# A change to a kernel

A Trainium2 kernel in raw Bass. Each change is traced through the code before it is run; then its result is given, and at the end why.

## The inputs

The reference program's inputs, by name, type and shape:

~~~text
x: float32 [32, 32, 512]
cond_128: float32 [32, 128]
fside_S_0: float32 [32]
L0_cond_weight: float32 [32, 8, 9]
L0_cond_c_weight: float32 [32, 128]
L0_ffn_w_gate: float32 [8, 170, 64]
L0_ffn_w_up: float32 [8, 170, 64]
L0_ffn_w_down: float32 [8, 64, 170]
L1_cond_W0: float32 [128, 128]
L1_cond_b0: float32 [128]
L1_cond_W1: float32 [128, 128]
L1_cond_b1: float32 [128]
L1_cond_W2: float32 [128, 8]
L1_cond_b2: float32 [8]
L1_cond_weight: float32 [8, 32, 32, 1]
L1_cond_bias_k: float32 [8, 32]
L1_ffn_gate_w: float32 [32, 512]
L1_ffn_expert_w: float32 [32, 512, 512]
L1_ffn_expert_b: float32 [32, 512]
~~~

## The kernel

This version passes the check below. Parts that the changes do not touch are left out, as marked.

~~~python
import concourse.bass as bass
from concourse import mybir
from contextlib import ExitStack
F32 = mybir.dt.float32
F32R = mybir.dt.float32r
BF16 = mybir.dt.bfloat16
I32 = mybir.dt.int32
U32 = mybir.dt.uint32
ALU = mybir.AluOpType
ACT = mybir.ActivationFunctionType
AX = mybir.AxisListType
P = 128
NB, CH, D = 32, 32, 512
TOK = NB * CH
NT = TOK // P
NPT = P // CH
R = D // P
TAPS = 9
QW = P + 2
OCT = 8
IN8, HID8, OUT8 = D // OCT, 170, D // OCT
OB = P // OCT
HC = -(-HID8 // OB)
HALF = TOK // 2
TPH = NT // 2
BW = HC * IN8
KC = 8
E = 32
DC = D // P
U = 8
NW = 2 * U
EARLY, MIDDLE = 3, 12
LAG = 5
XU = 2
G0 = E // U - 1
CHUNKS = TOK // P
XMAX = 16
PADROW = 1 << 20
C_ID, C_IO, C_MK, C_TRI, C_THR, C_ONE = 0, 128, 160, 164, 196, 204
CF_W = C_ONE + P
B_UP, B_ONE = 0, P
CB_W = 2 * P
GROUPS = {
# ... lines 44 to 47 left out
NETS, MIX, KEPT = (sum(w for _, w in GROUPS[g]) for g in ("nets", "mix", "kept"))
def split(ap, group):
    out, at = [], 0
    for _, w in GROUPS[group]:
        out.append(ap[:, at:at + w])
        at += w
    return out
def build_adaln_ffn(nc, a):
    ctx = ExitStack()
    with ctx:
        def dram(name, shape, dt):
            return nc.dram_tensor(name, shape, dt, kind="Internal").ap()
# ... lines 60 to 63 left out
        def region(size):
            at = cur[0]
            cur[0] += -(-size // 32) * 32
            assert cur[0] <= nc.sbuf_usable_end, (cur[0], nc.sbuf_usable_end)
            return at
        def put(name, shape, dt, at):
            return nc.alloc_sbuf_tensor_at(name, shape, dt, offset=at)
        def own(name, shape, dt):
            n = 4 if dt != BF16 else 2
            for s in shape[1:]:
                n *= s
            return put(name, shape, dt, region(n))
        class Cursor:
            def __init__(self, at, size):
                self.at, self.end = at, at + size
            def put(self, name, shape, dt):
                n = 4 if dt != BF16 else 2
                for s in shape[1:]:
                    n *= s
                t = put(name, shape, dt, self.at)
                self.at += -(-n // 32) * 32
                assert self.at <= self.end, name
                return t
        MB = R * HC * P * 4
        YB = R * TOK * 4
# ... lines 89 to 99 left out
        acc = own("acc", [P, NT, D], F32)
# ... lines 101 to 103 left out
        combT = put("combT", [E, NT, P], F32, r_t)
# ... lines 105 to 135 left out
        cbf, gwt, rec = split(kept[:], "kept")
        cbf = cbf.bitcast(BF16)
        gwt = gwt.rearrange("p (c e) -> p c e", e=E)
        rec = rec.bitcast(I32).rearrange("p (j k w) -> p j k w", k=2, w=4)
        eb = own("eb", [E, D], F32)
        bd = own("bd", [P, NT, P], F32)
        rect = own("rect", [P, U, 4], I32)
        amat = own("amat", [P, NT, E], BF16)
        att = own("att", [NB, KC], F32)
        sm = own("sm", [NB, 4], F32)
# ... lines 146 to 152 left out
        mx = own("mx", [P, 8], F32)
        ix = own("ix", [P, 8], U32)
        oh = own("oh", [P, 2, E], F32)
        gap_th = own("gap_th", [P, 2], F32)
        gap, th = gap_th[:, 0:1], gap_th[:, 1:2]
        comb = own("comb", [P, NT, E], F32)
        junk = own("junk", [P, E], F32)
        sidf = own("sidf", [P, 2], F32)
        sid = own("sid", [P, NT, 2], I32)
        counts = own("counts", [E, 2], F32)
        cnt, incl = counts[:, 0:1], counts[:, 1:2]
        more = own("more", [E, 1], F32)
        before = own("before", [E, XMAX], F32)
        lst = own("lst", [1, 2 * XMAX + 1 + XMAX], F32)
        todo = own("todo", [1, 2 * XMAX + 1], I32)
        bank = [ctx.enter_context(nc.psum_tensor(f"bank{i}", [P, 512], F32)) for i in range(8)]
        CONV = bank[0:2]
        CBB = bank[2:4]
        PG, PU = bank[2:4], bank[5:7]
        PD = (bank[4], bank[7])
        G, UU, DN = bank[0:2], bank[2:4], bank[5:7]
        BY, BT = bank[4], bank[7]
        EBB = DN
        XT, RS = bank[0:2], bank[2:4]
        def LG(j):
            return DN[0] if j == TPH - 1 else G[0]
        def PS(j):
            return DN[0] if j in (TPH - 2, TPH - 1) else UU[0]
        def sem(name):
            return ctx.enter_context(nc.semaphore(name))
        wc_in, cf_in, nets_in, mix_in, sel_in, kept_in, eb_in, base_in = (
            sem(s) for s in ("wc_in", "cf_in", "nets_in", "mix_in", "sel_in", "kept_in", "eb_in", "base_in"))
        XPG = (0, 1, 2, 4, 8)
        xp_in = [sem(f"xp_in{g}") for g in range(len(XPG) - 1)]
        acc_in = sem("acc_in")
        pads_in = sem("pads_in")
        w_in = [sem(f"w_in{b}") for b in range(NW)]
        dve_chain, act_chain = sem("dve_chain"), sem("act_chain")
        ctx_mm, diag_done, cb_mm, cb_done = (sem(s) for s in ("ctx_mm", "diag_done", "cb_mm", "cb_done"))
        h1_mm, h1_done, h2_mm, h2_done = (sem(s) for s in ("h1_mm", "h1_done", "h2_mm", "h2_done"))
        att_mm, att_max, att_exp, att_done = (sem(s) for s in ("att_mm", "att_max", "att_exp", "att_done"))
        attx_mm, attx_done, mix_done = (sem(s) for s in ("attx_mm", "attx_done", "mix_done"))
        asum_done, scale_mm, tern_done = (sem(s) for s in ("asum_done", "scale_mm", "tern_done"))
        pg_mm, pg_done, pu_mm, pu_done, pd_mm, pd_done = (sem(s) for s in ("pg_mm", "pg_done", "pu_mm", "pu_done", "pd_mm", "pd_done"))
        conv_mm, convt_done, y0hi_done, y0lo_done = (sem(s) for s in ("conv_mm", "convt_done", "y0hi_done", "y0lo_done"))
        g_mm, u_mm, silu_done, h_done, hhi_done, hlo_done = (sem(s) for s in ("g_mm", "u_mm", "silu_done", "h_done", "hhi_done", "hlo_done"))
        d_mm, acc_done = sem("d_mm"), sem("acc_done")
        y_mm, y_done, yt_mm, yt_done, lg_mm = (sem(s) for s in ("y_mm", "y_done", "yt_mm", "yt_done", "lg_mm"))
        y_stored = [sem(f"y_stored{i}") for i in range(2)]
        gap_done, th_done, choice_done, pos_mm, slots_done, combt_done, eb_mm, acc2_done = (
            sem(s) for s in ("gap_done", "th_done", "choice_done", "pos_mm", "slots_done", "combt_done", "eb_mm", "acc2_done"))
        recs_out = sem("recs_out")
        combt_mm = sem("combt_mm")
        cnt_mm, more_done, incl_mm, before_done, list_mm, todo_done = (
            sem(s) for s in ("cnt_mm", "more_done", "incl_mm", "before_done", "list_mm", "todo_done"))
        rec_in = [sem(f"rec_in{b}") for b in range(U)]
        yg_in = [sem(f"yg_in{b}") for b in range(U)]
        res_out = sem("res_out")
        yg_zero, pool_steps, sp_steps = sem("yg_zero"), sem("pool_steps"), sem("sp_steps")
        xt_mm, xt_done, r_mm, res_done = (sem(s) for s in ("xt_mm", "xt_done", "r_mm", "res_done"))
        out_base = sem("out_base")
        ident = cf[:, C_ID:C_ID + P]
        iota = cf[:, C_IO:C_IO + E]
        bmask = cf[:, C_MK:C_MK + NPT]
        ones = cf[:, C_ONE:C_ONE + P]
        block = ctx.enter_context(nc.Block())
        TABLES = 2 * OCT
        BATCHES = [(g, b) for g in range(2, NT) for b in range(NPT)]
        def batches_by(i):
            return min(len(BATCHES), (i + 1) * len(BATCHES) // (TABLES - 1))
        CONV_BESIDE = {i // 2: BATCHES[batches_by(i) - 1][0] if BATCHES[batches_by(i) - 1][1] == NPT - 1 else BATCHES[batches_by(i) - 1][0] - 1
                       for i in range(TABLES) if batches_by(i) // NPT > batches_by(i - 1) // NPT}
        @block.sync
        def _(sp):
            sp.dma_start(wc[:], a["wc"]).then_inc(wc_in, 16)
            for n, (g0, g1) in enumerate(zip(XPG, XPG[1:])):
                sp.dma_start(xp[:, NPT * g0:NPT * g1], a["xp"][:, NPT * g0:NPT * g1]).then_inc(xp_in[n], 16)
                if n == 0:
                    sp.dma_start(base[:], a["base"]).then_inc(base_in, 16)
            sp.dma_start(sel[:], a["sel"]).then_inc(sel_in, 16)
            sp.dma_start(kept[:], a["kept"]).then_inc(kept_in, 16)
            sp.dma_start(eb[:], a["eb"]).then_inc(eb_in, 16)
            sp.dma_start(acc[:], a["x"].rearrange("(j p) d -> p j d", p=P)).then_inc(acc_in, 16)
            sp.dma_start(slots.rearrange("(c p e) w -> p c (e w)", p=P, e=E),
                         a["pads"].unsqueeze(1).to_broadcast([P, CHUNKS + 1, 4 * E])).then_inc(pads_in, 16)
            def load_w(e, b):
                for h_ in range(2):
                    sp.dma_start(wbuf[b][:, 2 * h_:2 * h_ + 2],
                                 a["w"][bass.ds(e, 1), :, 2 * h_:2 * h_ + 2].rearrange("a p c d -> p (a c) d")).then_inc(w_in[b], 16)
            def load_rec(chunk, e, b):
                sp.dma_start(rect[:, b], slots_v[bass.ds(chunk, 1), :, bass.ds(e, 1), :].rearrange("c p e w -> (c p) (e w)")).then_inc(rec_in[b], 16)
# ... lines 244 to 247 left out
            def store_y(j):
                sp.wait_ge(y_done, j + 1)
                sp.dma_start(y_tab[P * j:P * (j + 1)], yv[:, j % 2]).then_inc(y_stored[j % 2], 16)
            for j in range(NT):
# ... lines 252 to 262 left out
            for j in range(NT):
                sp.wait_ge(acc2_done, j + 1)
                sp.dma_start(a["out"][P * j:P * (j + 1)], acc[:, j]).then_inc(out_base, 16)
            sp.dma_start(a["out"][TOK:TOK + P], acc[:, 0]).then_inc(out_base, 16)
            for t in range(MIDDLE, NW):
                load_w(t, t)
# ... lines 269 to 299 left out
        def _(pool):
            for g in range(NT):
                pool.wait_ge(y0hi_done, g + 1)
                nc.gpsimd.tensor_tensor(y0lo[:, :, P * g:P * (g + 1)], convt[:, g % 2], y0hi[:, :, P * g:P * (g + 1)].bitcast(F32), ALU.subtract).then_inc(y0lo_done, 1)
            pool.wait_ge(pads_in, 16)
            pool.wait_ge(kept_in, 16)
            for j in range(NT):
                if j == NT - 2:
                    pool.wait_ge(d_mm, NT)
                    for b in range(U):
                        nc.gpsimd.memset(yg[b][:], 0.0).then_inc(yg_zero, 1)
                    pool.wait_ge(yg_zero, U)
                pool.wait_ge(slots_done, j + 1)
                for k in range(2):
                    pool.indirect_dma_start(out=slots, out_offset=bass.IndirectOffsetOnAxis(ap=sid[:, j, k:k + 1], axis=0),
                                            in_=rec[:, j, k], in_offset=None).then_inc(recs_out, 16)
            for i in range(2):
                pool.wait_ge(y_stored[i], NT // 2 * 16)
            last_token, last_row = pool.to_reg(TOK - 1), pool.to_reg(TOK + P - 1)
            def gather(n, b, used=None):
                pool.wait_ge(rec_in[b], n * 16)
                if used is not None:
                    pool.wait_ge(xt_mm, used)
                pool.sem_inc(pool_steps, 1)
                pool.indirect_dma_start(out=yg[b][:], out_offset=None, in_=y_tab,
                                        in_offset=bass.IndirectOffsetOnAxis(ap=rect[:, b, 0:1].bitcast(U32), axis=0),
                                        bounds_check=last_token, oob_is_err=False).then_inc(yg_in[b], 16)
            def scatter(t, b):
                pool.wait_ge(res_done, t + 1)
                if not (isinstance(t, int) and t == 0):
                    pool.wait_ge(res_out, t * 16)
                pool.sem_inc(pool_steps, 1)
                pool.indirect_dma_start(out=a["out"], out_offset=bass.IndirectOffsetOnAxis(ap=rect[:, b, 1:2].bitcast(U32), axis=0),
                                        in_=res[b][:], in_offset=None, compute_op=ALU.add,
                                        bounds_check=last_row).then_inc(res_out, 16)
            for t in range(U):
                gather(1, t)
                if t == LAG:
                    pool.wait_ge(out_base, 16 * (NT + 1))
                if t >= LAG:
                    scatter(t - LAG, t - LAG)
            with pool.Fori(0, G0) as g:
                for u in range(U):
                    gather(g + 2, u, g * U + (u + 1))
                    scatter(g * U + (U + u - LAG), (u - LAG) % U)
            for u in range(XU):
                gather(G0 + 2, u, E + u - U + 1)
                scatter(E + u - LAG, (u - LAG) % U)
            for t in range(E + XU - LAG, E + XU):
                scatter(t, t % U)
            pool.wait_ge(todo_done, 1)
            bodies = pool.value_load(todo[0:1, 2 * XMAX:2 * XMAX + 1], min_val=0, max_val=XMAX // XU - 1)
            with pool.If(bodies > 0):
                with pool.Fori(1, bodies + 1) as g:
                    for u in range(XU):
                        gather(g + (G0 + 2), u, g * XU + (E + u - XU + 1))
                    for u in range(XU):
                        scatter(g * XU + (E + u), u)
        @block.scalar
        def _(act):
            chain = [0]
            def link(ins):
                chain[0] += 1
                ins.then_inc(act_chain, 1)
                act.wait_ge(act_chain, chain[0])
            act.dma_start(nets[:], a["nets"]).then_inc(nets_in, 16)
            act.dma_start(cf[:], a["cf"]).then_inc(cf_in, 16)
# ... lines 367 to 372 left out
            for hm, bcol, h, hd in ((h1_mm, 0, h1, h1_done), (h2_mm, 1, h2, h2_done)):
                act.wait_ge(hm, 1)
                nc.scalar.activation(h[:], BY[:, NB * bcol:NB * (bcol + 1)], ACT.Gelu, bias=b01[:, bcol:bcol + 1]).then_inc(hd, 1)
                if bcol == 0:
                    act.wait_ge(cb_mm, 1)
                    for h_ in range(2):
                        nc.scalar.activation(cb[:].rearrange("p n c -> p (n c)")[:, 512 * h_:512 * (h_ + 1)], CBB[h_][:], ACT.Copy).then_inc(cb_done, 1)
            def conv_hi(g):
                act.wait_ge(convt_done, g + 1)
                nc.scalar.activation(y0hi[:, :, P * g:P * (g + 1)], convt[:, g % 2], ACT.Copy).then_inc(y0hi_done, 1)
            def gate_table(k):
                act.wait_ge(pg_mm, k + 1)
                for h_ in range(2):
                    v = nc.scalar.activation(mg[:, 2 * h_:2 * h_ + 2, :, OB * k:OB * (k + 1)],
                                             PG[h_][:, 0:BW // 2].rearrange("p (r c o) -> p r c o", r=2, o=OB), ACT.Copy)
                v.then_inc(pg_done, 1)
            def down_table(k):
                act.wait_ge(pd_mm, k + 1)
                for h_, (c0, c1) in enumerate(((0, 6), (6, HC))):
                    v = nc.scalar.activation(md[:, c0:c1, OUT8 * k:OUT8 * (k + 1)],
                                             PD[h_][:, 0:(c1 - c0) * OUT8].rearrange("p (c o) -> p c o", o=OUT8), ACT.Copy)
                v.then_inc(pd_done, 1)
            conv_hi(0)
            for g in range(NT):
# ... lines 397 to 401 left out
                if g == 1:
                    act.wait_ge(att_max, 1)
                    nc.scalar.activation(att[:], BY[0:NB, 64:64 + KC], ACT.Exp, bias=sm[:, 1:2], accum_out=sm[:, 2:3]).then_inc(att_exp, 1)
                if g == 4:
                    act.wait_ge(attx_mm, 1)
                    nc.scalar.activation(attx[:].rearrange("p g k -> p (g k)"), BT[:, 64:64 + NT * KC], ACT.Copy).then_inc(attx_done, 1)
            def silu(n):
                act.wait_ge(g_mm, n + 1)
                if n >= 2:
                    act.wait_ge(h_done, n - 1)
                nc.scalar.activation(stmp[:, n % 2], G[n % 2][:], ACT.Silu, scale=wsc[:, 0:1]).then_inc(silu_done, 1)
            def hid_hi(n):
                act.wait_ge(h_done, n + 1)
                nc.scalar.activation(hhi[:, n % HC], htmp[:, n % 2], ACT.Copy).then_inc(hhi_done, 1)
            def y_evac(j):
                act.wait_ge(y_mm, j + 1)
                if j == 0:
                    act.wait_ge(y0lo_done, NT)
                if j >= 2:
                    act.wait_ge(y_stored[j % 2], j // 2 * 16)
                    act.wait_ge(yt_mm, j - 1)
                nc.scalar.activation(yv[:, j % 2], BY[:], ACT.Identity, bias=aggb[:, j:j + 1]).then_inc(y_done, 1)
            def yt_evac(j):
                act.wait_ge(yt_mm, j + 1)
                if j >= 1:
                    act.wait_ge(lg_mm, j)
                nc.scalar.activation(yT[:].rearrange("p c t -> p (c t)"), BT[:], ACT.Copy).then_inc(yt_done, 1)
            def weight_tanh(j):
                act.wait_ge(gap_done, j + 1)
                nc.scalar.activation(th, gap, ACT.Tanh, scale=0.5).then_inc(th_done, 1)
            act.wait_ge(tern_done, 3)
            for half in range(2):
                for c in range(HC):
                    n = half * HC + c
                    if half == 0 and 1 <= c <= OCT:
                        down_table(c - 1)
                    silu(n)
                    if c >= 1:
                        hid_hi(n - 1)
                    if half == 1:
                        if c == 0:
                            y_evac(TPH - 1)
                        if c == 3:
                            yt_evac(TPH - 1)
                        if c == 6:
                            weight_tanh(TPH - 1)
                hid_hi(half * HC + HC - 1)
                for t in range(1, TPH):
                    j = half * TPH + t
                    y_evac(j - 1)
                    if t >= 2:
                        weight_tanh(j - 2)
                    yt_evac(j - 1)
                if half == 0:
                    weight_tanh(TPH - 2)
            weight_tanh(NT - 2)
            y_evac(NT - 1)
            yt_evac(NT - 1)
            weight_tanh(NT - 1)
            def evac(t, n, b, scattered=None):
                act.wait_ge(rec_in[b], n * 16)
                act.wait_ge(r_mm, t + 1)
                if scattered is not None:
                    act.wait_ge(res_out, scattered)
                nc.scalar.activation(res[b][:], RS[b % 2][:], ACT.Copy, scale=rect[:, b, 2:3].bitcast(F32)).then_inc(res_done, 1)
            for t in range(U):
                evac(t, 1, t)
            with act.Fori(0, G0) as g:
                for u in range(U):
                    evac(g * U + (U + u), g + 2, u, g * (16 * U) + 16 * (u + 1))
            for u in range(XU):
                evac(E + u, G0 + 2, u, 16 * (E + u - U + 1))
            act.wait_ge(todo_done, 1)
            bodies = act.value_load(todo[0:1, 2 * XMAX:2 * XMAX + 1], min_val=0, max_val=XMAX // XU - 1)
            with act.If(bodies > 0):
                with act.Fori(1, bodies + 1) as g:
                    for u in range(XU):
                        evac(g * XU + (E + u), g + (G0 + 2), u, g * (16 * XU) + 16 * (E + u - XU + 1))
        @block.vector
        def _(dve):
            chain = [0]
            def link(ins):
                chain[0] += 1
                ins.then_inc(dve_chain, 1)
                dve.wait_ge(dve_chain, chain[0])
            dve.wait_ge(cf_in, 16)
            dve.wait_ge(ctx_mm, 1)
            nc.vector.tensor_tensor(diag[:], BT[0:NB, 0:CH].unsqueeze(1).to_broadcast([NB, NB, CH]),
                                    ident[0:NB, 0:NB].unsqueeze(2).to_broadcast([NB, NB, CH]), ALU.mult).then_inc(diag_done, 1)
            dve.wait_ge(scale_mm, 1)
            nc.vector.tensor_scalar(wsc[:], BT[:, 32:35], 1.0 / (OCT * HID8 * IN8), None, ALU.mult).then_inc(dve_chain, 1)
            chain[0] += 1
            dve.wait_ge(dve_chain, chain[0])
            nc.vector.tensor_scalar(thr[:], wsc[:], 0.5, None, ALU.mult).then_inc(dve_chain, 1)
            nc.vector.tensor_scalar(nthr[:], wsc[:], -0.5, None, ALU.mult).then_inc(dve_chain, 1)
            nc.vector.tensor_tensor(sud[:], wsc[:, 1:2], wsc[:, 2:3], ALU.mult).then_inc(dve_chain, 1)
            chain[0] += 3
            dve.wait_ge(dve_chain, chain[0])
            def quantize(m):
                link(nc.vector.tensor_scalar(low[:], base[:, m], nthr[:, m:m + 1], None, ALU.is_lt))
                nc.vector.scalar_tensor_tensor(tern[:, m], base[:, m], thr[:, m:m + 1], low[:], ALU.is_gt, ALU.subtract).then_inc(tern_done, 1)
                dve.wait_ge(tern_done, m + 1)
            def conv_evac(g):
                dve.wait_ge(conv_mm, g + 1)
                if g == 0:
                    dve.wait_ge(cb_done, 2)
                if g >= 2:
                    dve.wait_ge(y0hi_done, g - 1)
                    dve.wait_ge(y0lo_done, g - 1)
                nc.vector.tensor_tensor(convt[:, g % 2].rearrange("p r (n c) -> p r n c", c=CH),
                                        CONV[g % 2][:].rearrange("p (n r c) -> p r n c", n=NPT, c=CH),
                                        cb[:, NPT * g:NPT * (g + 1)].unsqueeze(1).to_broadcast([P, R, NPT, CH]), ALU.add).then_inc(convt_done, 1)
            def up_table(k):
                dve.wait_ge(pu_mm, k + 1)
                for h_ in range(2):
                    v = nc.vector.tensor_copy(mu[:, 2 * h_:2 * h_ + 2, :, OB * k:OB * (k + 1)],
                                              PU[h_][:, 0:BW // 2].rearrange("p (r c o) -> p r c o", r=2, o=OB))
                v.then_inc(pu_done, 1)
            def mixed_kernel(t):
                link(nc.vector.tensor_tensor(prod[:], wrep, attx[:, t].unsqueeze(1).to_broadcast([P, CH, KC]), ALU.mult))
                link(nc.vector.tensor_reduce(aggt[:], prod[:], AX.X, ALU.add))
                nc.vector.tensor_tensor(bd[:, t].rearrange("p (b o) -> p b o", b=NPT),
                                        aggt[:].unsqueeze(1).to_broadcast([P, NPT, CH]),
                                        bmask.unsqueeze(2).to_broadcast([P, NPT, CH]), ALU.mult).then_inc(mix_done, 1)
                dve.wait_ge(mix_done, t + 1)
            quantize(0)
# ... lines 528 to 530 left out
            for g in range(NT):
# ... lines 532 to 536 left out
                if g == 1:
                    dve.wait_ge(att_mm, 1)
                    link(nc.vector.reduce_max(sm[:, 0:1], BY[0:NB, 64:64 + KC], axis=AX.X))
                    nc.vector.tensor_scalar(sm[:, 1:2], sm[:, 0:1], -1.0, None, ALU.mult).then_inc(att_max, 1)
                if g == 2:
                    dve.wait_ge(att_exp, 1)
                    link(nc.vector.reciprocal(sm[:, 3:4], sm[:, 2:3]))
                    nc.vector.tensor_scalar(att[:], att[:], sm[:, 3:4], None, ALU.mult).then_inc(att_done, 1)
                if g == NT - 1:
                    dve.wait_ge(attx_done, 1)
                    dve.wait_ge(mix_in, 16)
                    link(nc.vector.tensor_tensor(prod[:, 0:NT, :], attx[:], bkr.unsqueeze(1).to_broadcast([P, NT, KC]), ALU.mult))
                    link(nc.vector.tensor_reduce(aggb[:], prod[:, 0:NT, :], AX.X, ALU.add))
            def hidden(n):
                dve.wait_ge(silu_done, n + 1)
                dve.wait_ge(u_mm, n + 1)
                if n >= 2:
                    dve.wait_ge(hhi_done, n - 1)
                    dve.wait_ge(hlo_done, n - 1)
                nc.vector.tensor_tensor(htmp[:, n % 2], UU[n % 2][:], stmp[:, n % 2], ALU.mult).then_inc(h_done, 1)
            def hid_lo(n):
                dve.wait_ge(hhi_done, n + 1)
                nc.vector.tensor_tensor(hlo[:, n % HC], htmp[:, n % 2], hhi[:, n % HC].bitcast(F32), ALU.subtract).then_inc(hlo_done, 1)
            def acc_evac(j):
                if j == 0:
                    dve.wait_ge(acc_in, 16)
                dve.wait_ge(d_mm, j + 1)
                nc.vector.scalar_tensor_tensor(acc[:, j], DN[j % 2][:], sud[:, 0:1], acc[:, j], ALU.mult, ALU.add).then_inc(acc_done, 1)
            def choose(j):
                dve.wait_ge(lg_mm, j + 1)
                link(nc.vector.max(mx[:], LG(j)[:, 0:E]))
                nc.vector.tensor_tensor(gap, mx[:, 0:1], mx[:, 1:2], ALU.subtract).then_inc(gap_done, 1)
                link(nc.vector.max_index(ix[:], mx[:], LG(j)[:, 0:E]))
                for k in range(2):
                    link(nc.vector.tensor_scalar(oh[:, k], iota, ix[:, k:k + 1], None, ALU.is_equal))
                link(nc.vector.tensor_tensor(amat[:, j], oh[:, 0], oh[:, 1], ALU.add))
            def weigh(j):
                dve.wait_ge(th_done, j + 1)
                for k, s in ((0, 0.5), (1, -0.5)):
                    link(nc.vector.tensor_scalar(rec[:, j, k, 2:3].bitcast(F32), th, s, 0.5, ALU.mult, ALU.add))
                link(nc.vector.tensor_scalar(comb[:, j], oh[:, 0], rec[:, j, 0, 2:3].bitcast(F32), None, ALU.mult))
                nc.vector.scalar_tensor_tensor(comb[:, j], oh[:, 1], rec[:, j, 1, 2:3].bitcast(F32), comb[:, j], ALU.mult, ALU.add).then_inc(choice_done, 1)
            def place(j):
                dve.wait_ge(pos_mm, j + 1)
                link(nc.vector.scalar_tensor_tensor(lg[:], PS(j)[:, E:2 * E], float(E), iota, ALU.mult, ALU.add))
                for k in range(2):
                    link(nc.vector.scalar_tensor_tensor(junk[:], iota, ix[:, k:k + 1], lg[:], ALU.is_equal, ALU.mult, accum_out=sidf[:, k:k + 1]))
                nc.vector.tensor_copy(sid[:, j], sidf[:]).then_inc(slots_done, 1)
                dve.wait_ge(slots_done, j + 1)
            def add_bias(j):
                dve.wait_ge(eb_mm, j + 1)
                nc.vector.tensor_tensor(acc[:, j], acc[:, j], EBB[j % 2][:], ALU.add).then_inc(acc2_done, 1)
            dve.wait_ge(kept_in, 16)
            for half in range(2):
                for c in range(HC):
                    n = half * HC + c
                    hidden(n)
                    if c >= 1:
                        hid_lo(n - 1)
                    if half == 0 and 1 <= c <= NT:
                        mixed_kernel(c - 1)
                    if half == 1:
                        if c == 2:
                            place(TPH - 2)
# ... lines 601 to 604 left out
                        if c == 8:
                            place(TPH - 1)
                hid_lo(half * HC + HC - 1)
                for t in range(TPH):
                    j = half * TPH + t
                    if t >= 2:
                        choose(j - 2)
                        weigh(j - 2)
                        place(j - 2)
                    if j == NT - 1:
                        choose(j - 1)
                    acc_evac(j)
                if half == 0:
                    choose(TPH - 2)
                    weigh(TPH - 2)
            weigh(NT - 2)
            place(NT - 2)
            choose(NT - 1)
            weigh(NT - 1)
            place(NT - 1)
            for h_, bk in enumerate((BY, BT)):
                dve.wait_ge(combt_mm, h_ + 1)
                nc.vector.tensor_copy(combT[:, TPH * h_:TPH * (h_ + 1)].rearrange("e j t -> e (j t)"), bk[0:E, :]).then_inc(combt_done, 1)
            for j in range(NT):
                add_bias(j)
            def xt_evac(i, u, first=False):
                dve.wait_ge(xt_mm, i + 1)
                if not first:
                    dve.wait_ge(r_mm, i - 1)
                nc.vector.tensor_copy(xT[u % 2][:].rearrange("p c t -> p (c t)"), XT[u % 2][:]).then_inc(xt_done, 1)
            xt_evac(0, 0, True)
            xt_evac(1, 1, True)
            dve.wait_ge(cnt_mm, 1)
            link(nc.vector.tensor_copy(cnt, BY[0:E, 0:1]))
            nc.vector.tensor_scalar(junk[0:E, 0:8], cf[0:E, C_THR:C_THR + 8], cnt, 0.0, ALU.is_lt, ALU.add, accum_out=more[:]).then_inc(more_done, 1)
            dve.wait_ge(incl_mm, 1)
            link(nc.vector.tensor_copy(incl, BY[0:E, 0:1]))
            nc.vector.tensor_scalar(before[:], iota[0:E, 0:XMAX], incl, None, ALU.is_ge).then_inc(before_done, 1)
            dve.wait_ge(list_mm, 1)
            ends = lst[:, 2 * XMAX + 1:]
            link(nc.vector.tensor_copy(lst[:, 0:2 * XMAX + 1], BY[0:1, 0:2 * XMAX + 1]))
            link(nc.vector.tensor_scalar(ends, lst[:, 0:XMAX], float(E), None, ALU.is_ge))
            link(nc.vector.tensor_tensor(lst[:, 0:XMAX], lst[:, 0:XMAX], ends, ALU.subtract))
            link(nc.vector.scalar_tensor_tensor(lst[:, XMAX:2 * XMAX], iota[0:1, 0:XMAX], 1.0, lst[:, XMAX:2 * XMAX], ALU.add, ALU.subtract))
            link(nc.vector.scalar_tensor_tensor(junk[0:1, 0:XMAX], ends, float(CHUNKS), lst[:, XMAX:2 * XMAX], ALU.mult, ALU.max))
            link(nc.vector.tensor_copy(lst[:, XMAX:2 * XMAX], junk[0:1, 0:XMAX]))
            link(nc.vector.tensor_scalar(junk[0:1, 0:XMAX // XU - 1], cf[0:1, C_IO + XU:C_IO + XMAX:XU], lst[:, 2 * XMAX:2 * XMAX + 1], 0.0, ALU.is_lt, ALU.add,
                                         accum_out=lg[0:1, 0:1]))
            nc.vector.tensor_copy(todo[:, 2 * XMAX:2 * XMAX + 1], lg[0:1, 0:1]).then_inc(dve_chain, 1)
            chain[0] += 1
            link(nc.vector.tensor_copy(todo[:, 0:2 * XMAX], lst[:, 0:2 * XMAX]))
            nc.vector.engine_nop().then_inc(todo_done, 1)
            for t in range(2, U):
# ... lines 658 to 669 left out
        def _(pe):
            mm = nc.tensor.matmul
            def conv(g, b):
                if b == 0 and g in XPG:
                    pe.wait_ge(xp_in[XPG.index(g)], 16)
                if b == 0 and g >= 2:
                    pe.wait_ge(convt_done, g - 1)
                for s in range(3):
                    v = mm(CONV[g % 2][:, P * b:P * (b + 1)], xp[:, NPT * g + b, s:s + P], wc[:, s], start=(s == 0), stop=(s == 2))
                if b == NPT - 1:
                    v.then_inc(conv_mm, 1)
            def table(k, m, banks, made, used):
                if k >= 1:
                    pe.wait_ge(used, k)
                cut = BW // 2 if m < 2 else 6 * OUT8
                for h_, (c0, c1) in enumerate(((0, cut), (cut, BW))):
                    v = mm(banks[h_][:, 0:c1 - c0], perm[:, k], tern[:, m, c0:c1], start=True, stop=True)
                v.then_inc(made, 1)
# ... lines 688 to 692 left out
            mm(BT[0:NB, 0:CH], cond, cwt, start=True, stop=False)
            mm(BT[0:NB, 0:CH], ones[0:1, 0:NB], rows[0:1, 0:CH], start=False, stop=True).then_inc(ctx_mm, 1)
            mm(BY[:, 0:NB], w0s, cond, start=True, stop=True).then_inc(h1_mm, 1)
            for b in range(NPT):
                conv(1, b)
            pe.wait_ge(diag_done, 1)
            pe.wait_ge(asum_done, 3)
            mm(BT[:, 32:35], ones, asum[:], start=True, stop=True).then_inc(scale_mm, 1)
            for h_ in range(2):
                v = mm(CBB[h_][:], ones[0:NB, :], diag[:].rearrange("b n c -> b (n c)")[:, 512 * h_:512 * (h_ + 1)], start=True, stop=True)
            v.then_inc(cb_mm, 1)
            pe.wait_ge(h1_done, 1)
            mm(BY[:, NB:2 * NB], w1s, h1[:], start=True, stop=True).then_inc(h2_mm, 1)
            pe.wait_ge(cb_done, 2)
            pe.wait_ge(mix_in, 16)
            for g in range(OCT):
# ... lines 709 to 714 left out
                if g == 0:
                    pe.wait_ge(h2_done, 1)
                    mm(BY[0:NB, 64:64 + KC], h2[:], w2s, start=True, stop=False)
                    mm(BY[0:NB, 64:64 + KC], ones[0:1, 0:NB], rows[0:1, CH:CH + KC], start=False, stop=True).then_inc(att_mm, 1)
                if g == 3:
                    pe.wait_ge(sel_in, 16)
                    pe.wait_ge(att_done, 1)
                    for t in range(NT):
                        v = mm(BT[:, 64 + KC * t:64 + KC * (t + 1)], sel[:, t], att[:], start=True, stop=True)
                    v.then_inc(attx_mm, 1)
            pe.wait_ge(convt_done, NT)
            pe.wait_ge(pg_done, OCT)
            pe.wait_ge(pu_done, OCT)
            def hidden(n, half):
                c = n % HC
                if n % HC == 0:
                    pe.wait_ge(y0hi_done, (half + 1) * TPH)
                    pe.wait_ge(y0lo_done, (half + 1) * TPH)
                for banks, tab, used, made in ((G, mg, silu_done, g_mm), (UU, mu, h_done, u_mm)):
                    if n >= 2:
                        pe.wait_ge(used, n - 1)
                    for r in range(R):
                        for part, y in enumerate((y0hi, y0lo)):
                            v = mm(banks[n % 2][:], tab[:, r, c], y[:, r, HALF * half:HALF * (half + 1)],
                                   start=(r == 0 and part == 0), stop=(r == R - 1 and part == 1))
                    v.then_inc(made, 1)
            def y(j):
                pe.wait_ge(acc_done, j + 1)
                if j >= 1:
                    pe.wait_ge(y_done, j)
                mm(BY[:], bd[:, j], acc[:, j], start=True, stop=True).then_inc(y_mm, 1)
            def yt(j):
                pe.wait_ge(y_done, j + 1)
                if j >= 1:
                    pe.wait_ge(yt_done, j)
                for c in range(DC):
                    v = nc.tensor.transpose(BT[:, P * c:P * (c + 1)], yv[:, j % 2, P * c:P * (c + 1)], ident)
                v.then_inc(yt_mm, 1)
            def logits(j):
                pe.wait_ge(yt_done, j + 1)
                if j >= 1:
                    pe.wait_ge(choice_done, j)
                if j == TPH - 1:
                    pe.wait_ge(slots_done, j)
                for c in range(DC):
                    v = mm(LG(j)[:, 0:E], yT[:, c], gwt[:, c], start=(c == 0), stop=(c == DC - 1))
                v.then_inc(lg_mm, 1)
            def positions(j):
                pe.wait_ge(choice_done, j + 1)
                if j >= 1:
                    pe.wait_ge(slots_done, j)
                for t in range(j):
                    mm(PS(j)[:, E:2 * E], cbf[:, B_ONE:B_ONE + P], amat[:, t], start=(t == 0), stop=False)
                mm(PS(j)[:, E:2 * E], cbf[:, B_UP:B_UP + P], amat[:, j], start=(j == 0), stop=True).then_inc(pos_mm, 1)
            def bias(j):
                if j >= 2:
                    pe.wait_ge(acc2_done, j - 1)
                mm(EBB[j % 2][:], combT[:, j], eb[:], start=True, stop=True).then_inc(eb_mm, 1)
            L = TPH - 1
            beside_hidden = {0: (y, L), 1: (positions, L - 1), 2: (yt, L), 4: (logits, L), 7: (positions, L)}
            def beside_down(j):
                t = j % TPH
                return {**({1: (y, j - 1), 4: (yt, j - 1), 8: (logits, j - 1)} if t >= 1 else {}),
                        **({6: (positions, j - 2)} if t >= 2 else {})}
            def down(j):
                half, t = divmod(j, TPH)
                if j >= 2:
                    pe.wait_ge(acc_done, j - 1)
                if j == TPH:
                    pe.wait_ge(slots_done, TPH)
                steps = beside_down(j)
                for c in range(HC):
                    if t == 0:
                        pe.wait_ge(hhi_done, half * HC + c + 1)
                        pe.wait_ge(hlo_done, half * HC + c + 1)
                    for part, h in enumerate((hhi, hlo)):
                        v = mm(DN[j % 2][:], h[:, c, P * t:P * (t + 1)], md[:, c], start=(c == 0 and part == 0), stop=(c == HC - 1 and part == 1))
                    if c == HC - 1:
                        v.then_inc(d_mm, 1)
                    if c in steps:
                        step, tile = steps[c]
                        step(tile)
            for half in range(2):
                for c in range(HC):
                    if half == 1 and c == 1:
                        pe.wait_ge(choice_done, TPH - 1)
                    hidden(half * HC + c, half)
                    if half == 0 and c < OCT:
                        if c == 0:
                            pe.wait_ge(attx_done, 1)
                            pe.wait_ge(tern_done, 3)
                        table(c, 2, PD, pd_mm, pd_done)
                    if half == 1 and c in beside_hidden:
                        step, tile = beside_hidden[c]
                        step(tile)
                pe.wait_ge(pd_done, OCT)
                for t in range(TPH):
                    down(half * TPH + t)
            y(NT - 1)
            yt(NT - 1)
            positions(NT - 2)
            logits(NT - 1)
            positions(NT - 1)
            pe.wait_ge(y_done, NT)
            pe.wait_ge(yt_done, NT)
            for h_, bk in enumerate((BY, BT)):
                for t in range(TPH):
                    v = nc.tensor.transpose(bk[0:E, P * t:P * (t + 1)], comb[:, TPH * h_ + t], ident)
                v.then_inc(combt_mm, 1)
            pe.wait_ge(eb_in, 16)
            for j in range(NT):
                if j % TPH == 0:
                    pe.wait_ge(combt_done, j // TPH + 1)
                bias(j)
            def transposes(t, n, b, first=False):
                pe.wait_ge(yg_in[b], n * 16)
                if not first:
                    pe.wait_ge(xt_done, t - 1)
                for c in range(DC):
                    v = nc.tensor.transpose(XT[b % 2][:, P * c:P * (c + 1)], yg[b][:, P * c:P * (c + 1)], ident)
                v.then_inc(xt_mm, 1)
            def product(t, n, b, first=False):
                pe.wait_ge(xt_done, t + 1)
                pe.wait_ge(w_in[b], n * 32)
                if not first:
                    pe.wait_ge(res_done, t - 1)
                for c in range(DC):
                    v = mm(RS[b % 2][:], xT[b % 2][:, c], wbuf[b][:, c], start=(c == 0), stop=(c == DC - 1))
                v.then_inc(r_mm, 1)
            transposes(0, 1, 0, True)
            for j in range(NT):
                v = mm(BY[0:E, 0:1], amat[:, j], cbf[:, B_ONE:B_ONE + 1], start=(j == 0), stop=(j == NT - 1))
            v.then_inc(cnt_mm, 1)
            transposes(1, 1, 1, True)
            product(0, 1, 0, True)
            pe.wait_ge(more_done, 1)
            mm(BY[0:E, 0:1], cf[0:E, C_TRI:C_TRI + E], more[:], start=True, stop=True).then_inc(incl_mm, 1)
            pe.wait_ge(before_done, 1)
            mm(BY[0:1, 0:XMAX], ones[0:E, 0:1], before[:], start=True, stop=True)
            mm(BY[0:1, XMAX:2 * XMAX], more[:], before[:], start=True, stop=True)
            mm(BY[0:1, 2 * XMAX:2 * XMAX + 1], more[:], ones[0:E, 0:1], start=True, stop=True).then_inc(list_mm, 1)
            for t in range(2, U):
                transposes(t, 1, t)
# ... lines 858 to 879 left out
def layouts(i):
# ... lines 881 to 900 left out
    def hidden_pad(w, axis):
        shape = list(w.shape)
        shape[axis] = HC * OB
        p = np.zeros(shape, f)
        p[tuple(slice(0, n) for n in w.shape)] = w
        return p
# ... lines 907 to 918 left out
    o["wrep"] = np.tile(i["L1_cond_weight"][..., 0].transpose(2, 1, 0), (NPT, 1, 1))
    o["bkr"] = np.tile(i["L1_cond_bias_k"].T, (NPT, 1))
# ... lines 921 to 923 left out
    def bf16_bits(v):
        return (np.ascontiguousarray(v).view(np.uint32) >> 16).astype(np.uint16).reshape(P, -1).view(f)
# ... lines 926 to 929 left out
    S = np.zeros((OCT, OCT, OCT), f)
    S[0, 0, 0] = 1
    for n in range(1, OCT):
        S[0, n, n] = S[n, 0, n] = 1
        S[n, n, 0] = -1
# ... lines 935 to 956 left out
    rec = np.zeros((P, NT, 2, 4), np.int32)
# ... lines 958 to 968 left out
def kernel(**inputs):
    import numpy as np
    import concourse.bacc as bacc
    from concourse.bass_utils import run_bass_kernel_spmd
    arrays = layouts({k: np.asarray(v) for k, v in inputs.items()})
    nc = bacc.Bacc("TRN2", target_bir_lowering=False, num_devices=1)
    a = {k: nc.dram_tensor(f"in_{k}", v.shape, mybir.dt.from_np(v.dtype), kind="ExternalInput").ap() for k, v in arrays.items()}
    a["out"] = nc.dram_tensor("out", (TOK + P, D), F32, kind="ExternalOutput").ap()
    build_adaln_ffn(nc, a)
    r = run_bass_kernel_spmd(nc, [{f"in_{k}": v for k, v in arrays.items()}], core_ids=[0])
    return r.results[0]["out"][0:TOK].reshape(NB, CH, D)
~~~

## The check

Each version is built for the chip and then run in the instruction-level simulator with its race detector on. The run must end, and the outputs must be finite and agree with the reference within bounds. A version can fail by a data race, a semaphore race, a deadlock, NaN or inf, wrong values, a read of memory that it has not written, or a refusal by the build. The simulator fills memory that was never written with NaN and refuses most reads of bytes that still belong to an earlier tile. The race detector takes semaphore waits and drains, with what follows from them, as order. Queue order serves between TensorE's matmuls and transposes, except in the row-tile case below; on another engine it does not order a compute instruction's write after an earlier compute instruction's read, whatever the distance. It also counts as data races, when nothing orders them, two engines on one PSUM bank and 32-partition quadrant, reads included; two matmuls from different row tiles of one tiling mode into one bank and quadrant; and two Pool instructions in which different Q7 cores both read or both write the same 16 partitions, the cores being counted from each operand's start partition. A wait on an engine's compute instruction covers its earlier compute instructions. Most reads of SBUF or PSUM bytes last written under another tensor's name are refused, padding included.

## Change 1, to the kernel above

~~~diff
--- before.py
+++ after.py
@@ -172,7 +172,7 @@
         PD = (bank[4], bank[7])
         G, UU, DN = bank[0:2], bank[2:4], bank[5:7]
         BY, BT = bank[4], bank[7]
-        EBB = DN
+        EBB = (DN[0], G[1], UU[1], DN[1])
         XT, RS = bank[0:2], bank[2:4]
         def LG(j):
             return DN[0] if j == TPH - 1 else G[0]
@@ -202,7 +202,7 @@
         gap_done, th_done, choice_done, pos_mm, slots_done, combt_done, eb_mm, acc2_done = (
             sem(s) for s in ("gap_done", "th_done", "choice_done", "pos_mm", "slots_done", "combt_done", "eb_mm", "acc2_done"))
         recs_out = sem("recs_out")
-        combt_mm = sem("combt_mm")
+        combt_mm, amat_done = sem("combt_mm"), sem("amat_done")
         cnt_mm, more_done, incl_mm, before_done, list_mm, todo_done = (
             sem(s) for s in ("cnt_mm", "more_done", "incl_mm", "before_done", "list_mm", "todo_done"))
         rec_in = [sem(f"rec_in{b}") for b in range(U)]
@@ -426,6 +426,12 @@
                 if j >= 1:
                     act.wait_ge(lg_mm, j)
                 nc.scalar.activation(yT[:].rearrange("p c t -> p (c t)"), BT[:], ACT.Copy).then_inc(yt_done, 1)
+            def combt_evac(half):
+                act.wait_ge(combt_mm, half + 1)
+                if half == 0:
+                    act.wait_ge(hlo_done, 2 * HC)
+                nc.scalar.activation(combT[:, TPH * half:TPH * (half + 1)].rearrange("e j t -> e (j t)"),
+                                     (G[1], BY)[half][0:E, :], ACT.Copy).then_inc(combt_done, 1)
             def weight_tanh(j):
                 act.wait_ge(gap_done, j + 1)
                 nc.scalar.activation(th, gap, ACT.Tanh, scale=0.5).then_inc(th_done, 1)
@@ -454,10 +460,12 @@
                     yt_evac(j - 1)
                 if half == 0:
                     weight_tanh(TPH - 2)
+            combt_evac(0)
             weight_tanh(NT - 2)
             y_evac(NT - 1)
             yt_evac(NT - 1)
             weight_tanh(NT - 1)
+            combt_evac(1)
             def evac(t, n, b, scattered=None):
                 act.wait_ge(rec_in[b], n * 16)
                 act.wait_ge(r_mm, t + 1)
@@ -480,9 +488,10 @@
         @block.vector
         def _(dve):
             chain = [0]
-            def link(ins):
-                chain[0] += 1
-                ins.then_inc(dve_chain, 1)
+            def link(*results):
+                for ins in results:
+                    chain[0] += 1
+                    ins.then_inc(dve_chain, 1)
                 dve.wait_ge(dve_chain, chain[0])
             dve.wait_ge(cf_in, 16)
             dve.wait_ge(ctx_mm, 1)
@@ -567,13 +576,12 @@
                 link(nc.vector.max(mx[:], LG(j)[:, 0:E]))
                 nc.vector.tensor_tensor(gap, mx[:, 0:1], mx[:, 1:2], ALU.subtract).then_inc(gap_done, 1)
                 link(nc.vector.max_index(ix[:], mx[:], LG(j)[:, 0:E]))
-                for k in range(2):
-                    link(nc.vector.tensor_scalar(oh[:, k], iota, ix[:, k:k + 1], None, ALU.is_equal))
-                link(nc.vector.tensor_tensor(amat[:, j], oh[:, 0], oh[:, 1], ALU.add))
+                link(nc.vector.tensor_scalar(oh[:, 0], iota, ix[:, 0:1], None, ALU.is_equal),
+                     nc.vector.tensor_scalar(oh[:, 1], iota, ix[:, 1:2], None, ALU.is_equal))
+                nc.vector.tensor_tensor(amat[:, j], oh[:, 0], oh[:, 1], ALU.add).then_inc(amat_done, 1)
             def weigh(j):
                 dve.wait_ge(th_done, j + 1)
-                for k, s in ((0, 0.5), (1, -0.5)):
-                    link(nc.vector.tensor_scalar(rec[:, j, k, 2:3].bitcast(F32), th, s, 0.5, ALU.mult, ALU.add))
+                link(*(nc.vector.tensor_scalar(rec[:, j, k, 2:3].bitcast(F32), th, s, 0.5, ALU.mult, ALU.add) for k, s in ((0, 0.5), (1, -0.5))))
                 link(nc.vector.tensor_scalar(comb[:, j], oh[:, 0], rec[:, j, 0, 2:3].bitcast(F32), None, ALU.mult))
                 nc.vector.scalar_tensor_tensor(comb[:, j], oh[:, 1], rec[:, j, 1, 2:3].bitcast(F32), comb[:, j], ALU.mult, ALU.add).then_inc(choice_done, 1)
             def place(j):
@@ -585,7 +593,7 @@
                 dve.wait_ge(slots_done, j + 1)
             def add_bias(j):
                 dve.wait_ge(eb_mm, j + 1)
-                nc.vector.tensor_tensor(acc[:, j], acc[:, j], EBB[j % 2][:], ALU.add).then_inc(acc2_done, 1)
+                nc.vector.tensor_tensor(acc[:, j], acc[:, j], EBB[j % TPH][:], ALU.add).then_inc(acc2_done, 1)
             dve.wait_ge(kept_in, 16)
             for half in range(2):
                 for c in range(HC):
@@ -622,9 +630,6 @@
             choose(NT - 1)
             weigh(NT - 1)
             place(NT - 1)
-            for h_, bk in enumerate((BY, BT)):
-                dve.wait_ge(combt_mm, h_ + 1)
-                nc.vector.tensor_copy(combT[:, TPH * h_:TPH * (h_ + 1)].rearrange("e j t -> e (j t)"), bk[0:E, :]).then_inc(combt_done, 1)
             for j in range(NT):
                 add_bias(j)
             def xt_evac(i, u, first=False):
@@ -753,29 +758,36 @@
             def logits(j):
                 pe.wait_ge(yt_done, j + 1)
                 if j >= 1:
-                    pe.wait_ge(choice_done, j)
+                    pe.wait_ge(amat_done, j)
                 if j == TPH - 1:
                     pe.wait_ge(slots_done, j)
                 for c in range(DC):
                     v = mm(LG(j)[:, 0:E], yT[:, c], gwt[:, c], start=(c == 0), stop=(c == DC - 1))
                 v.then_inc(lg_mm, 1)
             def positions(j):
-                pe.wait_ge(choice_done, j + 1)
+                pe.wait_ge(amat_done, j + 1)
                 if j >= 1:
                     pe.wait_ge(slots_done, j)
                 for t in range(j):
                     mm(PS(j)[:, E:2 * E], cbf[:, B_ONE:B_ONE + P], amat[:, t], start=(t == 0), stop=False)
                 mm(PS(j)[:, E:2 * E], cbf[:, B_UP:B_UP + P], amat[:, j], start=(j == 0), stop=True).then_inc(pos_mm, 1)
             def bias(j):
-                if j >= 2:
-                    pe.wait_ge(acc2_done, j - 1)
-                mm(EBB[j % 2][:], combT[:, j], eb[:], start=True, stop=True).then_inc(eb_mm, 1)
+                if j >= TPH:
+                    pe.wait_ge(acc2_done, j - TPH + 1)
+                mm(EBB[j % TPH][:], combT[:, j], eb[:], start=True, stop=True).then_inc(eb_mm, 1)
             L = TPH - 1
             beside_hidden = {0: (y, L), 1: (positions, L - 1), 2: (yt, L), 4: (logits, L), 7: (positions, L)}
             def beside_down(j):
                 t = j % TPH
                 return {**({1: (y, j - 1), 4: (yt, j - 1), 8: (logits, j - 1)} if t >= 1 else {}),
                         **({6: (positions, j - 2)} if t >= 2 else {})}
+            def weights_across(half):
+                pe.wait_ge(choice_done, (half + 1) * TPH)
+                if half == 1:
+                    pe.wait_ge(y_done, NT)
+                for t in range(TPH):
+                    v = nc.tensor.transpose((G[1], BY)[half][0:E, P * t:P * (t + 1)], comb[:, TPH * half + t], ident)
+                v.then_inc(combt_mm, 1)
             def down(j):
                 half, t = divmod(j, TPH)
                 if j >= 2:
@@ -783,6 +795,8 @@
                 if j == TPH:
                     pe.wait_ge(slots_done, TPH)
                 steps = beside_down(j)
+                if j == NT - 1:
+                    steps[HC - 2] = (weights_across, 0)
                 for c in range(HC):
                     if t == 0:
                         pe.wait_ge(hhi_done, half * HC + c + 1)
@@ -797,7 +811,7 @@
             for half in range(2):
                 for c in range(HC):
                     if half == 1 and c == 1:
-                        pe.wait_ge(choice_done, TPH - 1)
+                        pe.wait_ge(amat_done, TPH - 1)
                     hidden(half * HC + c, half)
                     if half == 0 and c < OCT:
                         if c == 0:
@@ -811,20 +825,18 @@
                 for t in range(TPH):
                     down(half * TPH + t)
             y(NT - 1)
+            pe.wait_ge(eb_in, 16)
+            pe.wait_ge(combt_done, 1)
+            bias(0)
             yt(NT - 1)
             positions(NT - 2)
             logits(NT - 1)
+            for j in range(1, TPH):
+                bias(j)
             positions(NT - 1)
-            pe.wait_ge(y_done, NT)
-            pe.wait_ge(yt_done, NT)
-            for h_, bk in enumerate((BY, BT)):
-                for t in range(TPH):
-                    v = nc.tensor.transpose(bk[0:E, P * t:P * (t + 1)], comb[:, TPH * h_ + t], ident)
-                v.then_inc(combt_mm, 1)
-            pe.wait_ge(eb_in, 16)
-            for j in range(NT):
-                if j % TPH == 0:
-                    pe.wait_ge(combt_done, j // TPH + 1)
+            weights_across(1)
+            pe.wait_ge(combt_done, 2)
+            for j in range(TPH, NT):
                 bias(j)
             def transposes(t, n, b, first=False):
                 pe.wait_ge(yg_in[b], n * 16)
@@ -842,6 +854,7 @@
                     v = mm(RS[b % 2][:], xT[b % 2][:, c], wbuf[b][:, c], start=(c == 0), stop=(c == DC - 1))
                 v.then_inc(r_mm, 1)
             transposes(0, 1, 0, True)
+            pe.wait_ge(acc2_done, NT)
             for j in range(NT):
                 v = mm(BY[0:E, 0:1], amat[:, j], cbf[:, B_ONE:B_ONE + 1], start=(j == 0), stop=(j == NT - 1))
             v.then_inc(cnt_mm, 1)
~~~

### Trace

1. Hunks in order.
   - `EBB` goes from `DN` (banks 5, 6) to `(DN[0], G[1], UU[1], DN[1])`, banks 5, 1, 3, 6.
   - New semaphore `amat_done`.
   - New ScalarE `combt_evac(half)`: reads G[1] (bank 1) or BY (bank 4), writes `combT`, called before `weight_tanh(NT - 2)` and after `weight_tanh(NT - 1)`.
   - VectorE `link` takes several results. `choose` links the two `oh` writes together and marks `amat` with `amat_done`; `weigh` links both `rec` writes together.
   - `add_bias` and `bias` index `EBB[j % TPH]`. VectorE's combT copies are removed.
   - `logits`, `positions` and the half-1 c=1 wait use `amat_done`.
   - `weights_across(0)` runs inside `down(7)` at c=9.
   - The tail issues `bias(0..3)` earlier, then `weights_across(1)`, then `bias(4..7)`.
   - `pe.wait_ge(acc2_done, NT)` is added after `transposes(0)`.

2. Constants: NT=8, TPH=4, HC=11, so hidden n runs 0..21. G is banks 0, 1; UU 2, 3; BY 4; DN 5, 6; BT 7. LG(3) is bank 5 and every other LG is bank 0. PS(2) and PS(3) are bank 5 and the others bank 2.

3. `link(*results)`. Both instructions are built as arguments, then each gets one increment, then one wait on the new total. The two `oh` writes go to different slices and read `ix`, which the `max_index` link completed. The two `rec` writes go to k=0 and k=1 and read `th`. Neither pair depends on itself. One engine does all the increments and the wait asks for the full count, so no partial count satisfies it.

4. Does the unlinked `amat` add leave its read of `oh` open against the next `choose`? After it, `weigh(j)` calls `link(...)` on later VectorE instructions, and that wait covers the add. The last `comb` instruction of `weigh` also reads `oh`; `place(j)` links before the next `choose`. The tail order is choose(6), acc_evac(7), weigh(6), place(6), choose(7): the same cover. No VectorE instruction reads `amat`; the PE readers wait for `amat_done`. Lines 601 to 604 (presumably choose and weigh for tile 3) are left out.

5. Does `amat_done` guard everything that `choice_done` guarded for PE?
   - `logits(j)` overwrites LG after choose(j-1). Both reads of LG(j-1), `max` and `max_index`, are linked before the amat add, so amat_done ≥ j means they are finished. For j=7, amat_done 7 follows choose(6).
   - `positions(3)` writes bank 5, which choose(3) reads as LG(3). Its wait is amat_done 4, after those reads. place(2)'s read of bank 5 has slots_done 3.
   - At half 1, c=1, hidden(12) rewrites banks 0 and 2. amat_done 3 covers choose(2) on bank 0, and place(1), earlier on VectorE and waited for by `slots_done`, on bank 2.
   
   PE reads `comb` only in `weights_across`, which still waits for `choice_done`.

6. `gap` and `th`: can ScalarE overwrite `th` before weigh(j-1) has read it? `weight_tanh(j)` waits gap_done j+1, issued in choose(j) after weigh(j-1)'s links, whose waits finished those reads. choose(7) rewrites `gap` after weigh(6) saw th_done 7. `th` is closed by the links and `act.wait_ge(gap_done, j + 1)`, `gap` by `dve.wait_ge(th_done, j + 1)`.

7. `weights_across(0)` in `down(7)`. The steps at 1, 4, 6 and 8 keep their keys; 9 is free. It writes bank 1 while DN[1] (bank 6) has an open group. The PSUM page of the Trainium skill says a first-matmul flag clears bits only in its own 2 KiB bank, so that group survives. Bank 1's last reader is silu(21); down(4) waited hhi_done 22, which follows h_done 22 and so silu_done 22. `comb[:, 0..3]` is complete at choice_done 4. Shapes: [128, 32] in, [32, 128] out, four pieces filling 512 fp32 columns.

8. Deadlock around that point. PE at c=9 needs logits(6) (yt_done 7, amat_done 6), positions(5) (slots_done 5) and choice_done 4. ScalarE has issued y_evac(6), weight_tanh(5) and yt_evac(6) before combt_evac(0). VectorE gives amat_done 6 in choose(5), before choose(6) waits lg_mm 7, which c=8 supplies. combt_evac(0) then needs combt_mm 1 and hlo_done 22, both without any need of later ScalarE work. weight_tanh(6) follows, gap_done 7 coming from choose(6). acc_evac(7) needs d_mm 8 only, at c=10. The waits run forward; there is no cycle.

9. `combT` is written earlier and by another engine. What occupied offset `r_t` before? Lines 101 to 103 and the other placements are left out, so the overlay cannot be named. What is printed: `act.wait_ge(hlo_done, 2 * HC)` covers hid_lo(21), its reads of htmp, every VectorE `hidden` read of stmp, and, through hhi_done 22, ScalarE's own hid_hi reads. Temporaries of the hidden stage are closed by that wait. The printed lines show no conflict. Each half is fully written, 32 partitions by 512 fp32, before `bias` reads it under the same name.

10. Early biases.
    - bias(0), bank 5: the last reader is acc_evac(6); y(7) just waited acc_done 8. It also waits eb_in and combt_done 1.
    - bias(1), bank 1: its reader combt_evac(0) is done at combt_done 1.
    - bias(2), bank 3: last read by VectorE hidden(21), covered through hhi_done.
    - bias(3), bank 6: acc_evac(7), acc_done 8.
    
    While these run, VectorE reads only banks 0 and 2 (LG, PS) and ScalarE only BY and BT. bias(4..7) wait acc2_done 1, 2, 3, 4, matching the readers of banks 5, 1, 3, 6.

11. `add_bias(j)` rewrites `acc[:, j]`, which PE reads in y(j). eb_mm 1 is posted after y(7) on PE, and the tensor-engine page of the Trainium skill states that matmuls complete in program order, so all y reads are over. The index `j % 4` agrees on both sides.

12. `weights_across(1)` writes BY. y_evac(7) is its last reader, waited by `y_done, NT`. choice_done 8 needs weigh(7), hence weight_tanh(7), hence gap_done 8 from choose(7) on lg_mm 8, issued earlier by PE. combt_evac(1) then reads BY and posts combt_done 2. VectorE's place(7) needs pos_mm 8, also issued already, so acc2_done can advance for bias(4).

13. Removed waits. `yt_done, NT` guarded BT for the transposes; the new code does not put them in BT, and logits(7) waits yt_done 8 anyway. The old VectorE waits on combt_mm served only the removed copies.

14. Tail banks. transposes(0) writes bank 0; choose(7)'s reads ended by amat_done 8, waited in positions(7). XT[1] is bank 1, now read by add_bias(5), and RS[1] is bank 3, read by add_bias(6): could PE overwrite them? `pe.wait_ge(acc2_done, NT)` stands before transposes(1) and product(0). It also covers place(7) on bank 2. The count matmul writes BY after combt_done 2. VectorE reaches add_bias(7) without needing transposes(0), so this wait ends.

15. Forecast: no fault found. The riskiest new access is transposes(1) into bank 1 after add_bias(5) reads it, closed by `pe.wait_ge(acc2_done, NT)`; next is ScalarE's early write of `combT`, closed as far as printed by the `hlo_done` wait. The remaining doubt is the unseen overlay at `r_t`. A pass is expected.

Verdict before the run: it passes the check (chance of passing: 86 in 100).

### Result

The version passed the check.

## Why change 1 passed

A near version failed with a data race:

~~~text
PsumBankConflict: PSUM bank conflict (core 0): PE WRITE(bank1) and the earlier DVE READ(bank1) both use PSUM bank 1, partitions 0-31, and nothing orders them: the earlier instruction is DVE instruction #235 and engine PE is only synchronized with DVE instructions through #233.
Prior Instruction I-1947 : DVE TensorTensor wait:S[eb_mm]>=6 out=[dt.float32@acc_56_set+2560:[[4096, 128], [1, 512]]] in=[dt.float32@acc_56_set+2560:[[4096, 128], [1, 512]], dt.float32@bank1_set:[[512, 128], [1, 512]]] op=AluOpType.add  update:S[acc2_done]++1
[cut]
~~~

From that version to this one:

~~~diff
--- before.py
+++ after.py
@@ -855,4 +855,5 @@
                 v.then_inc(r_mm, 1)
             transposes(0, 1, 0, True)
+            pe.wait_ge(acc2_done, NT)
             for j in range(NT):
                 v = mm(BY[0:E, 0:1], amat[:, j], cbf[:, B_ONE:B_ONE + 1], start=(j == 0), stop=(j == NT - 1))
~~~

The weakest place is the reuse of the bias banks as transpose banks. With `EBB = (DN[0], G[1], UU[1], DN[1])`, `add_bias(5)` reads `G[1]`, bank 1, and `XT, RS = bank[0:2], bank[2:4]` makes bank 1 also `XT[1]`. `transposes(1, 1, 1, True)` is called with `first=True`, so it skips its `xt_done` wait, and its `yg_in` wait says nothing of VectorE's bias adds. The last `bias(7)` waits only `acc2_done` 4.

In this version `pe.wait_ge(acc2_done, NT)` makes PE wait for all eight adds before it writes bank 1.

The near version lacks exactly that line. Its message names the VectorE read: `S[eb_mm]>=6` and `acc_56_set+2560` (5 × 512) make it `add_bias(5)`. PE is known only through DVE #233, two instructions earlier: `add_bias(3)`, which is `acc2_done` 4. The PE write is not named; `transposes(1)` is likely, as the first PE write to bank 1 after the biases.

Earlier, `EBB = DN` used banks 5 and 6, which `XT` and `RS` never touch. The rule is the message's and the PSUM page's: two engines on one bank and quadrant must be ordered.

On a chip. No chip run of this version is shown, and a pass in the simulator leaves that open.

The trace in hindsight. The forecast was right, and step 14 decided it: it asked whether PE could overwrite bank 1 under `add_bias(5)` and closed that with `pe.wait_ge(acc2_done, NT)`, the very line the near version lacks. Recounted: `bias(4..7)` wait `acc2_done` 1 to 4; `hidden(12)` uses banks 0 and 2; `LG(7)` and `PS(7)` are banks 0 and 2.

Step 9 rested on left-out placements at `r_t`, and step 4 on the left-out lines in VectorE's second half. For these inputs the pass settles both doubts in the simulator: the earlier ScalarE write of `combT` met no race, and neither did the unlinked `amat` add's read of `oh`.

To carry over. When accumulation or bias output is spread over more PSUM banks, list the next user of each added bank and check that its engine waits for the last reader there, above all where a `first` flag skips the usual wait.
